# A change to a kernel

A Trainium2 kernel in raw Bass. Each change is traced through the code before it is run; then its result is given, and at the end why.

## The kernel

This version passes the check below. Parts that the changes do not touch are left out, as marked.

~~~python
import concourse.bass as bass
from concourse import mybir
from contextlib import ExitStack
F32 = mybir.dt.float32
F32R = mybir.dt.float32r
BF16 = mybir.dt.bfloat16
U32 = mybir.dt.uint32
ALU = mybir.AluOpType
ACT = mybir.ActivationFunctionType
AX = mybir.AxisListType.X
ds = bass.ds
P = 128
D = 128
TOKENS = 1024
TT = TOKENS // P
# ... lines 16 to 18 left out
EPS = 1e-5
NEG = -1e30
# ... lines 21 to 26 left out
GROUP = 4
# ... lines 28 to 39 left out
E1 = 4
F1 = 512
FB1 = F1 // P
R1 = 256
RB1 = R1 // P
# ... lines 45 to 48 left out
COL_N = [1] * 16 + [RB1, E1 * FB1, E0 * FB0]
# ... lines 50 to 55 left out
        self.sem, self.total = sem, 0
    def at(self, n):
        return self.total + n
# ... lines 59 to 65 left out
        self.ps = ctx.enter_context(nc.psum_tensor("banks", [P, 8, 512], F32))
    def sb(self, name, shape, dtype=F32, ctx=None):
        self.names += 1
        return (ctx or self.ctx).enter_context(self.nc.sbuf_tensor(f"{name}_{self.names}", shape, dtype))
    def sig(self, name, again=False):
        if name not in self.signals:
            self.signals[name] = self.ended.pop() if again and self.ended else \
                Signal(self.ctx.enter_context(self.nc.semaphore(name)))
        return self.signals[name]
# ... lines 75 to 78 left out
    def col(self, name, n=0):
        at = sum(COL_N[:COLS.index(name)]) + n
        return self.cols[:, at:at + 1]
# ... lines 82 to 87 left out
def layernorm_rows(k, src, dst, gain=None, shift=None, twice=False):
    step, rooted = k.sig("norm_step"), k.sig("norm_rooted")
# ... lines 90 to 113 left out
        def _(pool):
            pool.wait_ge(step.sem, variance)
            pool.tensor_tensor(k.stat[:, 2, 0:TT], k.moments[:, 0:TT, 1], k.half[:, 0:TT],
                               ALU.pow).then_inc(rooted.sem, 1)
    rooted.total += 1
def norms_and_clears(k, once, twice, turned, queries_by_row, keys_by_row, values, zeros, mask, peaks):
    S = {name: k.sig("norms_" + name) for name in ("scaled", "rooted", "cleared", "normed", "turned", "kept", "hidden")}
# ... lines 121 to 134 left out
            v.wait_ge(S["rooted"].sem, S["rooted"].at(1))
            for t in range(TT):
                v.tensor_scalar(twice[:, t, :], k.x[:, t, :], k.moments[:, t, 0:1], k.stat[:, 2, t:t + 1], ALU.subtract,
                                ALU.mult).then_inc(S["normed"].sem, 1)
            v.wait_ge(S["turned"].sem, S["turned"].at(4))
# ... lines 140 to 142 left out
            v.wait_ge(S["rooted"].sem, S["rooted"].at(2))
# ... lines 144 to 146 left out
            last.then_inc(S["hidden"].sem, 1)
            v.wait_ge(S["hidden"].sem, S["hidden"].at(1))
            v.tensor_tensor(once[:], once[:], k.row_of_tiles("L0_ffn_o_b", TT), ALU.add).then_inc(S["hidden"].sem, 1)
        @block.tensor
        def _(pe):
            for t in range(TT):
                pe.wait_ge(S["normed"].sem, S["normed"].at(t + 1))
                pe.transpose(k.ps[:, t // 4, t % 4 * P:(t % 4 + 1) * P], twice[:, t, :],
                             k.ident[:]).then_inc(S["turned"].sem, 1)
        @block.scalar
        def _(act):
            act.wait_ge(S["turned"].sem, S["turned"].at(TT))
            act.activation(turned[:, 512:1024], k.ps[:, 1, :], ACT.Identity, bias=k.col("L0_ffn_ln1_b"),
                           scale=k.col("L0_ffn_ln1_w")).then_inc(S["kept"].sem, 1)
        @block.gpsimd
        def _(pool):
            pool.wait_ge(S["scaled"].sem, S["scaled"].at(1))
            pool.tensor_tensor(k.stat[:, 2, 0:TT], root[:, 0, 0:TT], k.half[:, 0:TT], ALU.pow).then_inc(S["rooted"].sem, 1)
            pool.memset(values[:], 0.0).then_inc(S["cleared"].sem, 1)
            pool.wait_ge(S["scaled"].sem, S["scaled"].at(2))
            pool.tensor_tensor(k.shift[:, 0:TT], root[:, 1, 0:TT], k.half[:, 0:TT], ALU.pow).then_inc(S["rooted"].sem, 1)
            pool.memset(mask[:], 0.0).then_inc(S["cleared"].sem, 1)
            pool.memset(peaks[:], NEG).then_inc(S["cleared"].sem, 1)
            pool.wait_ge(S["cleared"].sem, S["cleared"].at(5))
# ... lines 171 to 173 left out
    turned, kept = k.sig("turned"), k.sig("turned_kept")
    with k.nc.Block() as block:
        @block.tensor
        def _(pe):
            for t in range(TT):
                pe.transpose(k.ps[:, t // 4, t % 4 * P:(t % 4 + 1) * P], src[:, t, :],
                             k.ident[:]).then_inc(turned.sem, 1)
        @block.vector
        def _(v):
            v.wait_ge(turned.sem, turned.at(4))
            if gain is None:
                v.tensor_copy(dst[:, 0:512], k.ps[:, 0, :]).then_inc(kept.sem, 1)
            else:
                v.tensor_scalar(dst[:, 0:512], k.ps[:, 0, :], gain, shift, ALU.mult, ALU.add).then_inc(kept.sem, 1)
        @block.scalar
        def _(act):
            act.wait_ge(turned.sem, turned.at(TT))
            if gain is None:
                act.activation(dst[:, 512:1024], k.ps[:, 1, :], ACT.Copy).then_inc(kept.sem, 1)
            else:
                act.activation(dst[:, 512:1024], k.ps[:, 1, :], ACT.Identity, bias=shift,
                               scale=gain).then_inc(kept.sem, 1)
    turned.total += TT
    kept.total += 2
def project_rows(k, src, w, take):
    ready = k.sig("rows_ready")
    with k.nc.Block() as block:
        @block.tensor
        def _(pe):
            for t in range(TT):
                pe.matmul(k.ps[:, t // 4, t % 4 * P:(t % 4 + 1) * P], src[:, t * P:(t + 1) * P], w, start=True,
                          stop=True).then_inc(ready.sem, 1)
        @block.vector
        def _(v):
            v.wait_ge(ready.sem, ready.at(TT))
            take(v, k.ps[:, 0:2, :].rearrange("p b (t d) -> p (b t) d", d=D))
    ready.total += TT
def keep(k, v, instruction):
    k.sig("vector_step").link(v, instruction)
PIECES = CT // PREP + 1
LAG = 3
RING = 3
def slot_attention(k, A):
    nc = k.nc
    W = PREP * P
    N = CT + 1
    S = {name: k.sig("slot_" + name) for name in (
        "constants", "columns", "rows", "squares", "x", "varied", "rooted", "shifted", "normed", "turned", "kept", "keys", "high",
        "low", "scaled", "biases", "bias_kept", "transposed", "arranged", "combined", "combined_kept", "sigma", "x_varied",
        "x_rooted", "x_normed", "spread", "made", "q_varied", "q_rooted", "q_normed", "q_turned", "q_kept", "q_made", "q_high",
        "q_low", "scored", "largest", "bias", "expd", "copied", "inverted", "subbed", "weighed", "weighed_high",
        "valued", "added", "cleared", "counted", "summed", "vsum", "biased", "rows_biased", "updated", "rows_made", "m_varied", "m_rooted",
        "m_normed", "m_turned", "m_kept", "w1_made", "gelu", "w2_made", "p_varied", "p_rooted")}
    loaded = [k.sig(f"context_loaded_{n}") for n in range(PIECES)]
    halves = (range(0, 4), range(4, 8))
    columns = (slice(0, 512), slice(512, 1024))
# ... lines 230 to 234 left out
    def wait(engine, name, n):
        if n > 0:
            engine.wait_ge(S[name].sem, n)
# ... lines 238 to 242 left out
        sb = lambda name, shape, dtype=F32: k.sb(name, shape, dtype, ctx=ctx)
        k_high = sb("k_high", [P, CTX], F32R)
        k_low = sb("k_low", [P, CTX], F32R)
        rows = sb("context_rows", [P, N, D])
        slots = sb("slots", [P, TT, D])
        normed = sb("slots_normed", [P, TT, D])
        turned = sb("slots_turned", [P, TOKENS])
        hidden = sb("slots_hidden", [P, TOKENS])
        update = sb("slots_update", [P, TOKENS])
        q_high = sb("q_high", [P, TOKENS], F32R)
        q_low = sb("q_low", [P, TOKENS], F32R)
        probs = sb("slot_probs", [P, RING, TOKENS])
# ... lines 255 to 264 left out
        bias = sb("slot_key_bias", [P, 1])
# ... lines 266 to 268 left out
        both = sb("slot_row_bias", [P, D])
        bn = sb("slot_bn", [P, TT, 6])
        moments = sb("slot_moments", [P, TT, 2])
# ... lines 272 to 297 left out
                sp.dma_start(k.rows[:], A["rows"].partition_broadcast(P)).then_inc(S["rows"].sem, 16)
# ... lines 299 to 509 left out
                    done("varied", v.tensor_scalar(k.moments[0:r, a:b, 1], k.moments[0:r, a:b, 1], EPS, None, ALU.add))
# ... lines 511 to 514 left out
                    done("shifted", v.scalar_tensor_tensor(out=k.shift[0:r, a:b], in0=k.moments[0:r, a:b, 0], scalar=-1.0,
                                                           in1=k.stat[0:r, 2, a:b], op0=ALU.mult, op1=ALU.mult))
# ... lines 517 to 551 left out
                    done("bias", v.tensor_scalar(small[0:n, r, 1:2], small[0:n, r, 0:1], -SLOT_SCALE, None, ALU.mult))
# ... lines 553 to 702 left out
                            done("counted", pool.tensor_tensor(sums[0:n], sums[0:n], rows[0:n, i, :], ALU.add))
# ... lines 704 to 723 left out
    S = {name: k.sig("parts_" + name) for name in ("laid", "projected", "whole", "high", "low", "zeroed")}
# ... lines 725 to 727 left out
        def _(pool):
            pool.memset(keys_by_row[:, :, :, ONE:ONE + 1].bitcast(F32), 1.0).then_inc(S["laid"].sem, 1)
            pool.memset(values[:, :, :, HD0:HD0 + 1], 1.0).then_inc(S["laid"].sem, 1)
            pool.affine_select(out=mask[:], in_=mask[:], compare_op=ALU.is_ge, fill=NEG, base=0, pattern=[[-1, P]],
                               channel_multiplier=1).then_inc(S["laid"].sem, 1)
            pool.memset(zeros[:], 0.0).then_inc(S["zeroed"].sem, 1)
            pool.wait_ge(S["laid"].sem, S["laid"].at(3))
        @block.sync
        def _(sp):
            sp.wait_ge(S["zeroed"].sem, S["zeroed"].at(1))
            sp.dma_start(sent[0:E0 * CAP, :].rearrange("(p r) d -> p (r d)", p=P), zeros[:]) \
              .then_inc(k.sig("experts_zeroed").sem, 16)
            sp.wait_ge(k.sig("experts_zeroed").sem, 16)
        first = SQUARE.index("L0_ffn_q_w")
        assert SQUARE[first:first + 3] == ["L0_ffn_q_w", "L0_ffn_k_w", "L0_ffn_v_w"]
        halves = (slice(0, 4), slice(4, 8))
# ... lines 744 to 746 left out
        def _(pe):
            for t in range(TT):
                pe.matmul(k.ps[:, t, 0:3 * D], xaT[:, t * P:(t + 1) * P],
                          k.squares[:, first:first + 3, :].rearrange("p n d -> p (n d)"), start=True,
                          stop=True).then_inc(S["projected"].sem, 1)
# ... lines 752 to 810 left out
def causal_attention(k, hidden, xaT, spare, context, sent):
    nc = k.nc
    with ExitStack() as ctx:
# ... lines 814 to 819 left out
        probs = k.sb("causal_probs", [P, 3, GROUP, TOKENS], ctx=ctx)
# ... lines 821 to 828 left out
        S = {name: k.sig("causal_" + name, True) for name in (
            "made", "taken_vector", "taken_scalar", "piece", "peaked", "negated", "selected", "added", "kept",
            "inverted")}
# ... lines 832 to 835 left out
        place = {unit: n for n, unit in enumerate(units)}
        by_vector = [unit for unit in units if unit[0] in ("fill", "back")]
        by_scalar = [unit for unit in units if unit[0] not in ("fill", "back")]
        taken = {unit: ("taken_vector", n + 1) for n, unit in enumerate(by_vector)}
# ... lines 840 to 847 left out
        def wait(engine, name, n):
            if n > 0:
                engine.wait_ge(S[name].sem, S[name].at(n))
# ... lines 851 to 856 left out
        with nc.Block() as block:
# ... lines 858 to 886 left out
                    last.then_inc(S["added"].sem, 1)
# ... lines 888 to 958 left out
                def keep(unit, tile):
                    wait_made(act, unit)
                    act.activation(tile[:].rearrange("p (b c) -> p b c", b=2), slot(unit),
                                   ACT.Copy).then_inc(S["taken_scalar"].sem, 1)
# ... lines 963 to 981 left out
            def _(pool):
                for g in range(NG):
                    for j in range(TT):
                        wait(pool, "taken_scalar", first_score[g, j])
                        diagonal = probs[:, j % 3, :, 0:P]
                        pool.affine_select(out=diagonal, in_=diagonal, compare_op=ALU.is_ge, fill=0.0, base=0,
                                           pattern=[[0, GROUP], [1, P]],
                                           channel_multiplier=-1).then_inc(S["selected"].sem, 1)
def route(k, xt, xtT, router, weights, scatter, gather):
    nc = k.nc
    with ExitStack() as ctx:
        sb = lambda name, shape, dtype=F32: k.sb(name, shape, dtype, ctx=ctx)
        logits = sb("logits", [P, TT, E0])
        best = sb("best", [P, TT, 8])
        place = sb("best_place", [P, TT, 8], U32)
        placef = sb("best_placef", [P, TT, 2])
        probs = sb("router_probs", [P, TT, E0])
        total = sb("router_total", [P, TT, 1])
        chosen = sb("chosen", [P, TT, 2 * E0])
        before = sb("chosen_before", [P, TT + 1, 2 * E0])
# ... lines 1002 to 1006 left out
        expert = sb("expert_number", [P, E0])
# ... lines 1008 to 1010 left out
        with nc.Block() as block:
            @block.gpsimd
            def _(pool):
                pool.iota(expert[:], [[1, E0]], base=0, channel_multiplier=0,
                          allow_small_or_imprecise_dtypes=True).then_inc(made.sem, 1)
                pool.iota(spare[:], [[2 * P, TT], [1, 2]], base=E0 * CAP, channel_multiplier=2,
                          allow_small_or_imprecise_dtypes=True).then_inc(made.sem, 1)
# ... lines 1018 to 1023 left out
            def _(pe):
                pe.wait_ge(k.sig("router_loaded").sem, 16)
                for t in range(TT):
                    pe.matmul(k.ps[:, 0, t * E0:(t + 1) * E0], xtT[:, t * P:(t + 1) * P], router[:], start=True,
                              stop=True).then_inc(ready.sem, 1)
            @block.vector
            def _(v):
                v.wait_ge(ready.sem, ready.at(TT))
                keep(k, v, v.tensor_copy(logits[:].rearrange("p t e -> p (t e)"), k.ps[:, 0, 0:TT * E0]))
                for t in range(TT):
                    keep(k, v, v.max(best[:, t, :], logits[:, t, :]))
                    keep(k, v, v.max_index(place[:, t, :], best[:, t, :], logits[:, t, :]))
                keep(k, v, v.tensor_copy(placef[:], place[:, :, 0:2]))
                keep(k, v, v.tensor_tensor(probs[:], logits[:], best[:, :, 0:1].to_broadcast([P, TT, E0]),
                                           ALU.subtract))
# ... lines 1039 to 1042 left out
            def _(act):
                act.activation(probs[:], probs[:], ACT.Exp).then_inc(exp_s.sem, 1)
# ... lines 1045 to 1060 left out
        with nc.Block() as block:
            @block.tensor
            def _(pe):
                pe.matmul(k.ps[:, 1, 0:TT * 2 * E0], upper[:], chosen[:].rearrange("p t e -> p (t e)"), start=True,
                          stop=False)
                pe.matmul(k.ps[:, 1, 0:TT * 2 * E0], k.ones[:], before[:, 0:TT, :].rearrange("p t e -> p (t e)"),
                          start=False, stop=True).then_inc(ready.sem, 1)
            @block.vector
            def _(v):
                both = lambda tile: tile[:].rearrange("p t (n e) -> p t n e", n=2)
# ... lines 1071 to 1098 left out
def sixteen_experts(k, A, xt, hidden_rows, weights, scatter, gather, sent, back):
    nc = k.nc
    got = nc.dram_tensor("experts_out", [E0 * CAP, D], F32, kind="Internal").ap()
    RING = 4
    S = {name: k.sig("expert_" + name) for name in (
        "sent", "biases", "bias_scaled", "turned", "input", "up", "gelu", "down", "scaled", "stored", "combined", "summed")}
    ROWS_IN = [k.sig(f"expert_rows_{n}") for n in range(E0 // RING)]
    BACK = [k.sig(f"expert_back_{t}") for t in range(TT)]
    LOADED = [k.sig(f"expert_loaded_{r}") for r in range(RING)]
    with ExitStack() as ctx:
        rows = k.sb("expert_rows", [P, E0, D], ctx=ctx)
        inputs = k.sb("expert_inputs_turned", [P, E0, P], ctx=ctx)
        w1 = k.sb("expert_w1", [P, RING, F0], ctx=ctx)
        w2 = k.sb("expert_w2", [P, RING, FB0, D], ctx=ctx)
        b2 = k.sb("expert_b2", [P, E0, D], ctx=ctx)
        hidden = k.sb("expert_hidden", [P, 2, FB0, P], ctx=ctx)
# ... lines 1115 to 1121 left out
            def _(sp):
                for half in range(2):
                    experts = slice(half * E0 // 2, (half + 1) * E0 // 2)
                    sp.dma_start(b2[:, experts, :], A["fc2_b"][experts, :].partition_broadcast(P)) \
                      .then_inc(S["biases"].sem, 16)
                for e in range(RING):
                    load(sp, e, e)
            @block.vector
            def _(v):
                v.wait_ge(S["biases"].sem, 2 * 16)
                v.tensor_scalar(b2[:], b2[:], KEEP, None, ALU.mult).then_inc(S["bias_scaled"].sem, 1)
                v.wait_ge(S["bias_scaled"].sem, S["bias_scaled"].at(1))
                v.tensor_tensor(k.x[:], k.x[:], hidden_rows[:], ALU.add).then_inc(S["summed"].sem, 1)
                for part in (k.zT[:, 0:LAT0], k.zT[:, REST0:KEYS]):
                    v.tensor_scalar(part, part, k.col("L1_xcond_ln1_w"), k.col("L1_xcond_ln1_b"), ALU.mult,
                                    ALU.add).then_inc(S["summed"].sem, 1)
                v.wait_ge(S["summed"].sem, S["summed"].at(3))
            @block.gpsimd
            def _(pool):
                for t in range(TT):
                    for n in range(2):
                        pool.indirect_dma_start(
                            out=sent, out_offset=bass.IndirectOffsetOnAxis(ap=scatter[:, t, n:n + 1], axis=0),
                            in_=xt[:, t, :], in_offset=None).then_inc(S["sent"].sem, 16)
                pool.wait_ge(S["sent"].sem, 2 * TT * 16)
# ... lines 1147 to 1154 left out
        def turn_rows(pe):
            for e in range(E0):
                pe.wait_ge(ROWS_IN[e // RING].sem, 16 * RING)
                pe.transpose(k.ps[:, e // 4, e % 4 * P:(e % 4 + 1) * P], rows[:, e, :], k.ident[:]) \
                  .then_inc(S["turned"].sem, 1)
            pe.wait_ge(S["input"].sem, S["input"].at(4))
        def keep_turned(copy, engine, banks):
            for b in banks:
                engine.wait_ge(S["turned"].sem, S["turned"].at(4 * b + 4))
                copy(inputs[:, 4 * b:4 * b + 4, :].rearrange("p e c -> p (e c)"), k.ps[:, b, :]) \
                    .then_inc(S["input"].sem, 1)
        def tensor_step(pe, e, r, q):
            if isinstance(e, int):
                pe.wait_ge(LOADED[q].sem, (e // RING + 1) * 2 * 16)
            else:
                pe.wait_ge(LOADED[q].sem, (e - q) * (2 * 16 // RING) + 2 * 16)
            if not early(e):
                pe.wait_ge(S["gelu"].sem, S["gelu"].at(-1) + e)
# ... lines 1173 to 1175 left out
            last.then_inc(S["up"].sem, 1)
            if not (isinstance(e, int) and e == 0):
                down(pe, e - 1, 1 - r, (q - 1) % RING)
        def down(pe, e, r, q):
            pe.wait_ge(S["gelu"].sem, S["gelu"].at(1) + e)
# ... lines 1181 to 1185 left out
            last.then_inc(S["down"].sem, 1)
        def vector_step(v, e, r, q):
            v.wait_ge(S["down"].sem, S["down"].at(1) + e)
# ... lines 1189 to 1191 left out
        def scalar_step(act, e, r, q):
            act.wait_ge(S["up"].sem, S["up"].at(1) + e)
            if not early(e):
                act.wait_ge(S["down"].sem, S["down"].at(-1) + e)
            for f in range(FB0):
                last = act.activation(hidden[:, r, f, :], k.ps[:, 4 + r, f * P:(f + 1) * P], ACT.Gelu,
                                      bias=k.cols[:, ds(e * FB0 + sum(COL_N[:-1]) + f, 1)])
            last.then_inc(S["gelu"].sem, 1)
        with nc.Block() as block:
            @block.sync
            def _(sp):
                for e in range(E0):
                    sp.dma_start(rows[:, e, :], sent[e * CAP:(e + 1) * CAP, :])\
                      .then_inc(ROWS_IN[e // RING].sem, 16)
                with sp.Fori(1, E0 // RING) as m:
                    for q in range(RING):
                        sp.wait_ge(S["down"].sem, S["down"].at(q + 1 - RING) + m * RING)
                        load(sp, m * RING + q, q)
            @block.tensor
            def _(pe):
                turn_rows(pe)
                run(pe, tensor_step)
                down(pe, E0 - 1, (E0 - 1) % 2, RING - 1)
# ... lines 1215 to 1226 left out
            def _(act):
                keep_turned(lambda to, bank: act.activation(to, bank, ACT.Copy), act, (2, 3))
                run(act, scalar_step)
            @block.gpsimd
            def _(pool):
                for m in range(E0 // RING):
                    a = m * RING
                    pool.wait_ge(S["scaled"].sem, S["scaled"].at(a + RING))
                    pool.dma_start(got[a * CAP:(a + RING) * CAP, :].rearrange("(e p) d -> p e d", p=CAP),
                                   result[:, a:a + RING, :]).then_inc(S["stored"].sem, 16)
                pool.wait_ge(S["stored"].sem, 16 * E0 // RING)
# ... lines 1238 to 1245 left out
def causal_layer(k, A):
    with ExitStack() as outer:
        hidden = k.sb("hidden", [P, TT, D], ctx=outer)
        normed = k.sb("hidden_normed", [P, TT, D], ctx=outer)
        sent = k.nc.dram_tensor("experts_in", [E0 * CAP + 2 * TOKENS, D], F32, kind="Internal").ap()
        turned = k.sb("hidden_turned", [P, TOKENS], ctx=outer)
        router = k.sb("router", [P, E0], ctx=outer)
        with ExitStack() as ctx:
            context = k.sb("attention_context", [P, TT, D], ctx=ctx)
            with k.nc.Block() as block:
                @block.sync
                def _(sp):
                    sp.dma_start(router[:], A["router0"]).then_inc(k.sig("router_loaded").sem, 16)
            causal_attention(k, hidden, turned, normed, context, sent)
            transpose_rows(k, context, turned)
        def take_output(v, rows):
            keep(k, v, v.tensor_tensor(hidden[:], hidden[:], rows, ALU.add))
        project_rows(k, turned, k.square("L0_ffn_o_w"), take_output)
        layernorm_rows(k, hidden[:], normed[:], gain=k.row("L0_ffn_ln2_w"), shift=k.row("L0_ffn_ln2_b"))
        transpose_rows(k, normed, turned)
        with ExitStack() as ctx:
            weights = k.sb("expert_weights", [P, TT, 2], ctx=ctx)
            scatter = k.sb("scatter_rows", [P, TT, 2], U32, ctx=ctx)
            gather = k.sb("gather_rows", [P, TT, 2], U32, ctx=ctx)
# ... lines 1270 to 1279 stand in the diff
        y = sb("dense_turned", [P, TOKENS])
# ... lines 1281 to 1287 stand in the diff
        logits = sb("dense_logits", [P, TT, 8])
        best = sb("dense_best", [P, TT, 8])
        place = sb("dense_place", [P, TT, 8], U32)
        placef = sb("dense_placef", [P, TT, 2])
        probs = sb("dense_probs", [P, TT, E1])
# ... lines 1293 to 1393 stand in the diff
                                             hidden[:, e % 2, f, t * P:(t + 1) * P], w2[:, e, f, :], start=f == 0,
# ... lines 1395 to 1426 stand in the diff
        layernorm_rows(k, k.x[:], normed[:], twice=True)
        transpose_rows(k, normed, k.zT[:, LAT0:REST0], k.col("L1_xcond_ln2_w"), k.col("L1_xcond_ln2_b"))
    with k.nc.Block() as block:
        @block.vector
        def _(v):
            modulation, lat = k.stat[:, 0, 0:1], k.zT[:, LAT0:REST0]
            keep(k, v, v.tensor_scalar(modulation, k.col("cond_1024"), 1.0, None, ALU.add))
            keep(k, v, v.tensor_scalar(lat, lat, modulation, k.col("cond_1024"), ALU.mult, ALU.add))
PAIRS = H1 // 2
HALVES = 2 * PAIRS
TQ = TT // 2
HALF = TQ * P
BLOCK = 4 * P
BLOCKS = -(-KEYS // BLOCK)
LAST = BLOCKS - 1
TILES = KEYS // P
# ... lines 1443 to 1486 left out
                    order += [("add", h - 1, i) for i in tiles_of(LAST)]
                    order.append(("evacuate", h - 1))
            elif s == LAST:
                adds = [("add", h, i) for i in tiles_of(s - 1)]
# ... lines 1491 to 1499 left out
                order += produce + [("add", h, i) for i in tiles_of(s - 1)]
# ... lines 1501 to 1511 left out
    order += [("add", h, i) for i in tiles_of(LAST)]
# ... lines 1513 to 1515 left out
def perceiver_attention(k, A, rows):
    nc = k.nc
    S = {name: k.sig("pair_" + name, True) for name in (
        "cleared", "weights_even", "weights_odd", "wo_even", "wo_odd", "made", "expd", "high", "low", "valued", "qhigh", "qlow", "shifted", "filled", "peaked",
        "largest", "negated", "added", "summed", "pooled", "denominated", "inverted", "evacuated", "scaled", "joined")}
# ... lines 1521 to 1523 left out
    place = {e: n for n, e in enumerate(entries)}
# ... lines 1525 to 1541 left out
    with ExitStack() as ctx:
# ... lines 1543 to 1549 left out
        probs = k.sb("pair_probs", [P, 2, 4, 2, HALF], ctx=ctx)
        total = k.sb("pair_total", [P, 2, HALF], ctx=ctx)
# ... lines 1552 to 1565 left out
        def wait(engine, name, n):
            if n > 0:
                engine.wait_ge(S[name].sem, S[name].at(n))
# ... lines 1569 to 1588 left out
            def _(v):
                v.memset(one_rows[:].bitcast(F32), 0.0).then_inc(S["cleared"].sem, 1)
                v.memset(peak[:], 0.0).then_inc(S["cleared"].sem, 1)
                wait(v, "cleared", 2)
                for row in (0, HD1):
                    v.memset(one_rows[row:row + 1].bitcast(F32), 1.0).then_inc(S["cleared"].sem, 1)
                wait(v, "cleared", 4)
        with nc.Block() as block:
# ... lines 1597 to 1614 left out
            def _(pe):
# ... lines 1616 to 1669 left out
                def scores(e, h, i, f):
# ... lines 1671 to 1677 left out
                    r, columns = ring_of(h // 2, i // 4), slice(i % 4 * P, i % 4 * P + n)
# ... lines 1679 to 1800 left out
            def _(v):
                def read_fill(f):
                    h, b, t = f[1:]
                    if h == 0:
                        wait(v, "filled", 2 * fill_number[f] + 2)
                        v.reduce_max(peaks[:, :, t, b], first_banks(f)[:, :, 0:width(b)],
                                     axis=AX).then_inc(S["peaked"].sem, 2)
                        return
                    for head in range(2):
# ... lines 1810 to 1812 left out
                        v.reduce_max(peaks[:, head, t, b:b + 1], fill_bank(f, head)[:, 0:width(b)],
                                     axis=AX).then_inc(S["peaked"].sem, 1)
                def add_sums(e, h, s, part):
# ... lines 1816 to 1818 left out
                    if s == 0 and part == "first":
                        if h:
                            wait(v, "pooled", number["pool", h - 1, LAST, "second"])
                        v.tensor_copy(total[:], probs_of(h, i)).then_inc(S["summed"].sem, 1)
                        return
                    wait(v, "summed", number[e] - 1)
                    both = slice(0, 1 if part == "second" and s < LAST else 2)
                    v.tensor_tensor(total[0:n, both], total[0:n, both], probs_of(h, i)[0:n, both],
                                    ALU.add).then_inc(S["summed"].sem, 1)
                for e in order:
                    if e[0] == "queries":
                        h = e[1]
                        wait(v, "qhigh", number[e])
                        v.tensor_tensor(q_low[h % 2][:], slot(e)[:, 0, :], q_high[h % 2][:].bitcast(F32),
                                        ALU.subtract).then_inc(S["qlow"].sem, 1)
                    elif e[0] == "produce":
                        kg, kb = e[1:3]
                        if kg is not None:
                            wait(v, "high", highs[e])
                            r = ring_of(kg, kb)
                            v.tensor_tensor(k_low[:, r, 0:width(kb)], slot(e)[:, 0, 0:width(kb)],
                                            k_high[:, r, 0:width(kb)].bitcast(F32), ALU.subtract).then_inc(S["low"].sem, 1)
# ... lines 1841 to 1845 left out
                    elif e[0] == "peak":
# ... lines 1847 to 1850 left out
                        v.reduce_max(peak_columns, peaks[:], axis=AX).then_inc(S["largest"].sem, 1)
                        wait(v, "largest", h + 1)
                        v.tensor_scalar(peak_columns, peak_columns, -1.0, None, ALU.mult).then_inc(S["negated"].sem, 1)
                    elif e[0] == "sum":
                        add_sums(e, *e[1:])
                    elif e[0] == "invert":
# ... lines 1857 to 1859 left out
                        v.reciprocal(part, part).then_inc(S["inverted"].sem, 1)
# ... lines 1861 to 1869 left out
            def _(pool):
                def add_sums(e, h, s, part):
# ... lines 1872 to 1876 left out
                    if s == LAST and part == "second":
                        wait(pool, "summed", number["sum", h, LAST, "second"])
                        wait(pool, "pooled", n - 1)
                        pool.tensor_tensor(pooled[:, 1:3], pooled[:, 1:3], total[:], ALU.add).then_inc(S["pooled"].sem, 1)
                        return
                    wait(pool, "summed", number["sum", h, s, "second"])
                    if s == LAST:
                        wait(pool, "expd", scored[h, 4 * s + 1])
# ... lines 1885 to 1888 left out
                    if part == "second":
                        wait(pool, "expd", scored[h, 4 * s + 3])
# ... lines 1891 to 1894 left out
                    wait(pool, "expd", scored[h, 4 * s + 2])
# ... lines 1896 to 1903 left out
                for e in order:
                    if e[0] == "pool":
                        add_sums(e, *e[1:])
                    elif e[0] == "scale":
# ... lines 1908 to 1910 left out
                        pool.tensor_tensor(raw[:], raw[:], inverse[:], ALU.mult).then_inc(S["scaled"].sem, 1)
def build(nc, A, out, stages=(1, 2, 3, 4)):
    with ExitStack() as ctx:
        k = Core(nc, ctx)
        k.cols = k.sb("column_parameters", [P, sum(COL_N)])
        k.ident = k.sb("identity", [P, P])
        k.ones = k.sb("ones", [P, P])
        k.half = k.sb("minus_half", [P, CT])
        k.stat = k.sb("row_statistics", [P, 3, CT + 1])
        k.bn = k.sb("row_bn_stats", [P, CT + 1, 6])
        k.moments = k.sb("row_moments", [P, CT + 1, 2])
        k.shift = k.sb("row_shift", [P, CT + 1])
        k.x = k.sb("x_rows", [P, TT, D])
        k.zT = k.sb("keys_normed_turned", [P, KEYS])
        with ExitStack() as first:
            k.rows = k.sb("row_parameters", [P, len(ROWS), D], ctx=first)
            k.squares = k.sb("square_weights", [P, len(SQUARE), D], ctx=first)
            slot_attention(k, A)
            if 2 in stages:
                causal_layer(k, A)
        if 3 in stages:
# ... lines 1932 to 1944 stand in the diff
    from concourse.bass_utils import run_bass_kernel_spmd
    a = {name: np.asarray(value) for name, value in inputs.items()}
    def heads(w, n):
        t = w.reshape(n, HD1, D).transpose(0, 2, 1)
        return np.concatenate([t, t], axis=2)
    laid = {
        "x": a["x"],
        "ctx_1024": a["ctx_1024"],
        "cols": np.concatenate([a[name].reshape(n, P) for name, n in zip(COLS, COL_N)]).T,
        "rows": np.stack([a[name].reshape(D) for name in ROWS]),
        "squares": np.stack([a[name] for name in SQUARE], axis=1),
        "router0": a["L0_ffn_router_w"],
        "fc1": a["L0_ffn_fc1_w"],
        "fc2": a["L0_ffn_fc2_w"].reshape(E0, FB0, P, D).transpose(0, 2, 1, 3),
        "fc2_b": a["L0_ffn_fc2_b"],
        "wq": heads(a["L1_xcond_Wq"], H1),
        "wk": a["L1_xcond_Wkv"][0:H1 * HD1].reshape(H1 // 2, 2 * HD1, D).transpose(0, 2, 1),
        "wv": a["L1_xcond_Wkv"][H1 * HD1:].reshape(H1 // 2, 2 * HD1, D).transpose(0, 2, 1),
        "wo": np.concatenate([a["L1_xcond_Wo"].T.reshape(H1, HD1, D)] * 2, axis=1),
# ... lines 1964 to 1981 left out
~~~

## The check

Each version is built for the chip and then run in the instruction-level simulator with its race detector on. The run must end, and the outputs must be finite and agree with the reference within bounds. A version can fail by a data race, a semaphore race, a deadlock, NaN or inf, wrong values, a read of memory that it has not written, or a refusal by the build. The simulator fills memory that was never written with NaN and refuses most reads of bytes that still belong to an earlier tile. The race detector takes semaphore waits and drains, with what follows from them, as order. Queue order serves between TensorE's matmuls and transposes, except in the row-tile case below; on another engine it does not order a compute instruction's write after an earlier compute instruction's read, whatever the distance. It also counts as data races, when nothing orders them, two engines on one PSUM bank and 32-partition quadrant, reads included; two matmuls from different row tiles of one tiling mode into one bank and quadrant; and two Pool instructions in which different Q7 cores both read or both write the same 16 partitions, the cores being counted from each operand's start partition. A wait on an engine's compute instruction covers its earlier compute instructions. Most reads of SBUF or PSUM bytes last written under another tensor's name are refused, padding included.

## Change 1, to the kernel above

~~~diff
--- before.py
+++ after.py
@@ -1270,10 +1270,17 @@
             back = k.sb("experts_back", [P, TT, 2, D], ctx=ctx)
             route(k, normed, turned, router, weights, scatter, gather)
             sixteen_experts(k, A, normed, hidden, weights, scatter, gather, sent, back)
-def dense_experts(k, A):
+def dense_experts(k, A, out):
     nc = k.nc
-    S = {name: k.sig("dense_" + name) for name in (
-        "loaded", "router_up", "router_gelu", "router_down", "up", "gelu", "down", "added", "counted")}
+    S = {name: k.sig("dense_" + name, True) for name in (
+        "router_loaded", "up_loaded", "down_loaded", "numbered", "varied", "rooted", "normed", "turned", "kept_scalar",
+        "kept_vector", "router_up", "router_gelu", "router_down", "taken", "shifted", "expd", "up", "gelu", "down", "added",
+        "stored")}
+    halves = (range(0, TT // 2), range(TT // 2, TT))
+    columns = (slice(0, 512), slice(512, 1024))
+    def wait(engine, name, n):
+        if n > 0:
+            engine.wait_ge(S[name].sem, S[name].at(n))
     with ExitStack() as ctx:
         sb = lambda name, shape, dtype=F32: k.sb(name, shape, dtype, ctx=ctx)
         normed = sb("dense_normed", [P, TT, D])
@@ -1281,7 +1288,7 @@
         rw1 = sb("router_w1", [P, R1])
         rw2 = sb("router_w2", [P, RB1, E1])
         rb2 = sb("router_b2", [P, E1])
-        be2 = sb("dense_b2", [E1, D])
+        be2 = sb("dense_b2", [P, E1, D])
         w1 = sb("dense_w1", [P, E1, F1])
         w2 = sb("dense_w2", [P, E1, FB1, D])
         hidden = sb("dense_hidden", [P, 2, FB1, TOKENS])
@@ -1293,101 +1300,39 @@
         total = sb("dense_total", [P, TT, 1])
         chosen = sb("dense_chosen", [P, 2, TT, E1])
         expert = sb("dense_expert", [P, E1])
-        weights_t = sb("dense_weights_turned", [E1, TOKENS])
+        both = lambda tile: tile.rearrange("p (b c) -> p b c", b=2)
         with nc.Block() as block:
             @block.sync
             def _(sp):
-                for tile, source in ((rw1[:], A["rW1"]), (rw2[:], A["rW2"]),
-                                     (rb2[:], A["rb2"][0].partition_broadcast(P)), (be2[:], A["be2"]),
-                                     (w1[:], A["We1"].rearrange("e d f -> d e f")),
-                                     (w2[:], A["We2"].rearrange("e p f d -> p e f d"))):
-                    sp.dma_start(tile, source).then_inc(S["loaded"].sem, 16)
-            @block.gpsimd
-            def _(pool):
-                pool.iota(expert[:], [[1, E1]], base=0, channel_multiplier=0,
-                          allow_small_or_imprecise_dtypes=True).then_inc(S["counted"].sem, 1)
-        layernorm_rows(k, k.x[:], normed[:])
-        transpose_rows(k, normed, y)
-        LOADED = 6 * 16
-        with nc.Block() as block:
+                for tile, source in ((rw1[:], A["rW1"]), (rw2[:], A["rW2"]), (rb2[:], A["rb2"][0].partition_broadcast(P)),
+                                     (be2[:], A["be2"].partition_broadcast(P))):
+                    sp.dma_start(tile, source).then_inc(S["router_loaded"].sem, 16)
+                sp.dma_start(w1[:], A["We1"].rearrange("e d f -> d e f")).then_inc(S["up_loaded"].sem, 16)
+                sp.dma_start(w2[:], A["We2"].rearrange("e p f d -> p e f d")).then_inc(S["down_loaded"].sem, 16)
+                rows = out[0].rearrange("(t p) d -> p t d", p=P)
+                for t in range(0, TT, 2):
+                    wait(sp, "added", TT * (E1 - 1) + t + 2)
+                    sp.dma_start(rows[:, t:t + 2, :], k.x[:, t:t + 2, :]).then_inc(S["stored"].sem, 16)
+                wait(sp, "stored", 16 * TT // 2)
             @block.tensor
             def _(pe):
-                pe.wait_ge(S["loaded"].sem, LOADED)
-                for f in range(RB1):
+                def up(e, f):
+                    n = FB1 * e + f
+                    if n < 2:
+                        wait(pe, "router_gelu", n + 1)
+                    else:
+                        wait(pe, "gelu", n - 1)
                     for c in range(2):
-                        pe.matmul(k.ps[:, 2 * f + c, :], rw1[:, f * P:(f + 1) * P], y[:, c * 512:(c + 1) * 512],
-                                  start=True, stop=True).then_inc(S["router_up"].sem, 1)
-                pe.wait_ge(S["router_gelu"].sem, RB1)
-                for t in range(TT):
-                    for f in range(RB1):
-                        last = pe.matmul(k.ps[:, 4, t * E1:(t + 1) * E1], hidden[:, 0, f, t * P:(t + 1) * P],
-                                         rw2[:, f, :], start=f == 0, stop=f == RB1 - 1)
-                last.then_inc(S["router_down"].sem, 1)
-            @block.scalar
-            def _(act):
-                for f in range(RB1):
-                    act.wait_ge(S["router_up"].sem, 2 * f + 2)
-                    act.activation(hidden[:, 0, f, :].rearrange("p (b c) -> p b c", b=2), k.ps[:, 2 * f:2 * f + 2, :],
-                                   ACT.Gelu, bias=k.col("L1_ffn_rb1", f)).then_inc(S["router_gelu"].sem, 1)
-            @block.vector
-            def _(v):
-                keep(k, v, v.memset(logits[:], NEG))
-                v.wait_ge(S["loaded"].sem, LOADED)
-                v.wait_ge(S["router_down"].sem, 1)
-                keep(k, v, v.tensor_tensor(logits[:, :, 0:E1],
-                                           k.ps[:, 4, 0:TT * E1].rearrange("p (t e) -> p t e", e=E1),
-                                           rb2[:].unsqueeze(1).to_broadcast([P, TT, E1]), ALU.add))
-                for t in range(TT):
-                    keep(k, v, v.max(best[:, t, :], logits[:, t, :]))
-                    keep(k, v, v.max_index(place[:, t, :], best[:, t, :], logits[:, t, :]))
-                keep(k, v, v.tensor_copy(placef[:], place[:, :, 0:2]))
-                keep(k, v, v.tensor_tensor(probs[:], logits[:, :, 0:E1], best[:, :, 0:1].to_broadcast([P, TT, E1]),
-                                           ALU.subtract))
-                for n in range(2):
-                    keep(k, v, v.tensor_tensor(chosen[:, n], expert[:].unsqueeze(1).to_broadcast([P, TT, E1]),
-                                               placef[:, :, n:n + 1].to_broadcast([P, TT, E1]), ALU.is_equal))
-                keep(k, v, v.tensor_tensor(chosen[:, 0], chosen[:, 0], chosen[:, 1], ALU.add))
-        with nc.Block() as block:
-            @block.scalar
-            def _(act):
-                act.activation(probs[:], probs[:], ACT.Exp).then_inc(S["counted"].sem, 1)
-            @block.vector
-            def _(v):
-                v.wait_ge(S["counted"].sem, 2)
-                keep(k, v, v.reduce_sum(total[:].squeeze(2), probs[:], axis=AX))
-                keep(k, v, v.reciprocal(total[:], total[:]))
-                keep(k, v, v.tensor_tensor(probs[:], probs[:], total[:].to_broadcast([P, TT, E1]), ALU.mult))
-                keep(k, v, v.tensor_tensor(probs[:], probs[:], chosen[:, 0], ALU.mult))
-        with nc.Block() as block:
-            @block.tensor
-            def _(pe):
-                for t in range(TT):
-                    pe.transpose(k.ps[0:E1, t // 4, t % 4 * P:(t % 4 + 1) * P], probs[:, t, :],
-                                 k.ident[:]).then_inc(S["down"].sem, 1)
-            @block.vector
-            def _(v):
-                v.wait_ge(S["down"].sem, TT)
-                keep(k, v, v.tensor_copy(weights_t[:].rearrange("e (b c) -> e b c", b=2), k.ps[0:E1, 0:2, :]))
-        S["down"].total += TT
-        def take_bias(v, rows):
-            keep(k, v, v.tensor_tensor(k.x[:], k.x[:], rows, ALU.add))
-        project_rows(k, weights_t, be2[:], take_bias)
-        with nc.Block() as block:
-            @block.tensor
-            def _(pe):
-                def up(e):
-                    for f in range(FB1):
-                        n = FB1 * e + f
-                        if n >= 2:
-                            pe.wait_ge(S["gelu"].sem, n - 1)
-                        for c in range(2):
-                            last = pe.matmul(k.ps[:, 2 * (f % 2) + c, :], w1[:, e, f * P:(f + 1) * P],
-                                             y[:, c * 512:(c + 1) * 512], start=True, stop=True)
-                        last.then_inc(S["up"].sem, 1)
+                        last = pe.matmul(k.ps[:, 2 * (f % 2) + c, :], w1[:, e, f * P:(f + 1) * P], y[:, columns[c]], start=True,
+                                         stop=True)
+                    last.then_inc(S["up"].sem, 1)
                 def down(e):
-                    pe.wait_ge(S["gelu"].sem, FB1 * (e + 1))
+                    wait(pe, "gelu", FB1 * (e + 1))
+                    if e == 0:
+                        wait(pe, "down_loaded", 16)
+                        wait(pe, "taken", 1)
                     if e >= 2:
-                        pe.wait_ge(S["added"].sem, TT * (e - 1))
+                        wait(pe, "added", TT * (e - 1))
                     for t in range(TT):
                         for f in range(FB1):
                             last = pe.matmul(k.ps[:, 4 + 2 * (e % 2) + t // 4, t % 4 * P:(t % 4 + 1) * P],
@@ -1395,32 +1340,121 @@
                                              stop=f == FB1 - 1)
                         if t % 4 == 3:
                             last.then_inc(S["down"].sem, 1)
-                up(0)
+                for h in range(2):
+                    wait(pe, "normed", h + 1)
+                    for t in halves[h]:
+                        last = pe.transpose(k.ps[:, 6 + h, t % 4 * P:(t % 4 + 1) * P], normed[:, t, :], k.ident[:])
+                    last.then_inc(S["turned"].sem, 1)
+                wait(pe, "router_loaded", 4 * 16)
+                for c in range(2):
+                    wait(pe, ("kept_scalar", "kept_vector")[c], 1)
+                    for f in range(RB1):
+                        pe.matmul(k.ps[:, 2 * f + c, :], rw1[:, f * P:(f + 1) * P], y[:, columns[c]], start=True,
+                                  stop=True).then_inc(S["router_up"].sem, 1)
+                wait(pe, "up_loaded", 16)
+                up(0, 0)
+                wait(pe, "router_gelu", RB1)
+                for t in range(TT):
+                    for f in range(RB1):
+                        last = pe.matmul(k.ps[:, 4, t * E1:(t + 1) * E1], hidden[:, 1, f, t * P:(t + 1) * P], rw2[:, f, :],
+                                         start=f == 0, stop=f == RB1 - 1)
+                last.then_inc(S["router_down"].sem, 1)
+                for f in range(1, FB1):
+                    up(0, f)
                 for e in range(1, E1):
-                    up(e)
+                    for f in range(FB1):
+                        up(e, f)
                     down(e - 1)
                 down(E1 - 1)
             @block.scalar
             def _(act):
+                wait(act, "turned", 1)
+                act.activation(y[:, columns[0]], k.ps[:, 6, :], ACT.Copy).then_inc(S["kept_scalar"].sem, 1)
+                for f in range(RB1):
+                    wait(act, "router_up", RB1 + f + 1)
+                    act.activation(both(hidden[:, 1, f, :]), k.ps[:, 2 * f:2 * f + 2, :], ACT.Gelu,
+                                   bias=k.col("L1_ffn_rb1", f)).then_inc(S["router_gelu"].sem, 1)
                 for e in range(E1):
+                    if e == 1:
+                        wait(act, "router_down", 1)
+                    if e == 2:
+                        wait(act, "shifted", 1)
+                        act.activation(probs[:], probs[:], ACT.Exp).then_inc(S["expd"].sem, 1)
                     for f in range(FB1):
-                        act.wait_ge(S["up"].sem, FB1 * e + f + 1)
+                        wait(act, "up", FB1 * e + f + 1)
                         if e >= 2:
-                            act.wait_ge(S["down"].sem, S["down"].at(2 * (e - 1)))
-                        act.activation(hidden[:, e % 2, f, :].rearrange("p (b c) -> p b c", b=2),
-                                       k.ps[:, 2 * (f % 2):2 * (f % 2) + 2, :], ACT.Gelu,
+                            wait(act, "down", 2 * (e - 1))
+                        act.activation(both(hidden[:, e % 2, f, :]), k.ps[:, 2 * (f % 2):2 * (f % 2) + 2, :], ACT.Gelu,
                                        bias=k.col("L1_ffn_be1", e * FB1 + f)).then_inc(S["gelu"].sem, 1)
             @block.vector
             def _(v):
+                for h in range(2):
+                    a, b = halves[h][0], halves[h][-1] + 1
+                    for t in halves[h]:
+                        last = v.bn_stats(k.bn[:, t, :], k.x[:, t, :])
+                    keep(k, v, last)
+                    for t in halves[h]:
+                        last = v.bn_aggr(k.moments[:, t, :], k.bn[:, t, :])
+                    keep(k, v, last)
+                    v.tensor_scalar(k.moments[:, a:b, 1], k.moments[:, a:b, 1], EPS, None, ALU.add).then_inc(S["varied"].sem, 1)
+                for h in range(2):
+                    wait(v, "rooted", h + 1)
+                    for t in halves[h]:
+                        last = v.tensor_scalar(normed[:, t, :], k.x[:, t, :], k.moments[:, t, 0:1], k.stat[:, 2, t:t + 1],
+                                               ALU.subtract, ALU.mult)
+                    last.then_inc(S["normed"].sem, 1)
+                keep(k, v, v.memset(logits[:], NEG))
+                wait(v, "turned", 2)
+                v.tensor_copy(y[:, columns[1]], k.ps[:, 7, :]).then_inc(S["kept_vector"].sem, 1)
+                wait(v, "router_loaded", 4 * 16)
+                wait(v, "router_down", 1)
+                last = v.tensor_tensor(logits[:, :, 0:E1], k.ps[:, 4, 0:TT * E1].rearrange("p (t e) -> p t e", e=E1),
+                                       rb2[:].unsqueeze(1).to_broadcast([P, TT, E1]), ALU.add)
+                last.then_inc(S["taken"].sem, 1)
+                wait(v, "taken", 1)
+                for t in range(TT):
+                    last = v.max(best[:, t, :], logits[:, t, :])
+                keep(k, v, last)
+                v.tensor_tensor(probs[:], logits[:, :, 0:E1], best[:, :, 0:1].to_broadcast([P, TT, E1]),
+                                ALU.subtract).then_inc(S["shifted"].sem, 1)
+                for t in range(TT):
+                    last = v.max_index(place[:, t, :], best[:, t, :], logits[:, t, :])
+                keep(k, v, last)
+                keep(k, v, v.tensor_copy(placef[:], place[:, :, 0:2]))
+                wait(v, "numbered", 1)
+                for n in range(2):
+                    last = v.tensor_tensor(chosen[:, n], expert[:].unsqueeze(1).to_broadcast([P, TT, E1]),
+                                           placef[:, :, n:n + 1].to_broadcast([P, TT, E1]), ALU.is_equal)
+                keep(k, v, last)
+                keep(k, v, v.tensor_tensor(chosen[:, 0], chosen[:, 0], chosen[:, 1], ALU.add))
+                wait(v, "expd", 1)
+                keep(k, v, v.reduce_sum(total[:].squeeze(2), probs[:], axis=AX))
+                keep(k, v, v.reciprocal(total[:], total[:]))
+                keep(k, v, v.tensor_tensor(probs[:], probs[:], total[:].to_broadcast([P, TT, E1]), ALU.mult))
+                keep(k, v, v.tensor_tensor(probs[:], probs[:], chosen[:, 0], ALU.mult))
                 for e in range(E1):
                     for t in range(TT):
-                        v.wait_ge(S["down"].sem, S["down"].at(2 * e + t // 4 + 1))
+                        last = v.scalar_tensor_tensor(out=k.x[:, t, :], in0=be2[:, e, :], scalar=probs[:, t, e:e + 1],
+                                                      in1=k.x[:, t, :], op0=ALU.mult, op1=ALU.add)
+                    keep(k, v, last)
+                for e in range(E1):
+                    for t in range(TT):
+                        wait(v, "down", 2 * e + t // 4 + 1)
                         if e:
-                            v.wait_ge(S["added"].sem, TT * (e - 1) + t + 1)
+                            wait(v, "added", TT * (e - 1) + t + 1)
                         v.scalar_tensor_tensor(out=k.x[:, t, :],
                                                in0=k.ps[:, 4 + 2 * (e % 2) + t // 4, t % 4 * P:(t % 4 + 1) * P],
                                                scalar=probs[:, t, e:e + 1], in1=k.x[:, t, :], op0=ALU.mult,
                                                op1=ALU.add).then_inc(S["added"].sem, 1)
+            @block.gpsimd
+            def _(pool):
+                pool.iota(expert[:], [[1, E1]], base=0, channel_multiplier=0,
+                          allow_small_or_imprecise_dtypes=True).then_inc(S["numbered"].sem, 1)
+                for h in range(2):
+                    a, b = halves[h][0], halves[h][-1] + 1
+                    wait(pool, "varied", h + 1)
+                    pool.tensor_tensor(k.stat[:, 2, a:b], k.moments[:, a:b, 1], k.half[:, 0:b - a],
+                                       ALU.pow).then_inc(S["rooted"].sem, 1)
 def latents_turned(k):
     with ExitStack() as ctx:
         normed = k.sb("latents_normed", [P, TT, D], ctx=ctx)
@@ -1932,13 +1966,7 @@
             latents_turned(k)
             perceiver_attention(k, A, k.x)
         if 4 in stages:
-            dense_experts(k, A)
-        stored = k.sig("stored")
-        with nc.Block() as block:
-            @block.sync
-            def _(sp):
-                sp.dma_start(out[0].rearrange("(t p) d -> p t d", p=P), k.x[:]).then_inc(stored.sem, 16)
-                sp.wait_ge(stored.sem, 16)
+            dense_experts(k, A, out)
 def kernel(**inputs):
     import numpy as np
     import concourse.bacc as bacc
~~~

### Trace

1. Hunks.
- Hunk 1: `dense_experts` takes `out`; 21 signals through `k.sig(..., True)`; helper `wait` uses `.at(n)`.
- Hunk 2: `be2` grows from [4, 128] to [128, 4, 128].
- Hunk 3: `weights_t`, `layernorm_rows`, `transpose_rows`, `project_rows` and four blocks go; loads split over three semaphores; SP stores `k.x` in four DMAs; `up(e, f)`; `down` gains two waits.
- Hunk 4: transposes into banks 6, 7; router into banks 0-3 and 4, using `hidden[:, 1]`; layernorm, softmax and bias inline on VectorE; pow on Pool.
- Hunk 5: the final store block goes.

2. Signals. Reused signals come from `self.ended.pop()` and carry a `total`; every new wait goes through `S[name].at(n)`, so offsets are honoured. The code that fills `ended` and `link` are left out. `router_loaded` counts four DMAs and both waiters ask `4 * 16` = 64, the full count. `up_loaded` and `down_loaded` have one DMA each, waited at 16; `stored` at 16·8//2 = 64 for four DMAs. `taken` gets one increment and two waiters. `kept_scalar` and `kept_vector` are separate, so each signal has a single producer.

3. Layernorm, h=0 tiles 0-3, h=1 tiles 4-7. `bn_stats` writes `k.bn`, `keep`; `bn_aggr` writes `k.moments`, `keep`; the EPS add raises `varied` to 1, then 2. Pool waits `varied` h+1 and writes `k.stat[:, 2, 0:4]`, then `4:8`, from `k.half[:, 0:4]`. Do the two Pool instructions clash across cores? All operands start at partition 0, so core k holds the same 16 partitions in both, and the `iota` likewise. VectorE waits `rooted` h+1, which follows `varied` h+1 and so covers the means of that half. While Pool reads `moments[:, 0:4, 1]`, VectorE writes tiles 4-7, other bytes. The removed call had no gain, no shift and no `twice`, matching (x − mean)·(var + EPS)^half.

4. Banks 6 and 7. PE waits `normed` h+1 and transposes into bank 6+h. ScalarE reads bank 6 after `turned` 1 while PE may write bank 7: different banks. VectorE reads bank 7 after `turned` 2. The next PE write there is `down(1)`: bank 4+2+t//4 = 6, 7. PE has by then waited `kept_scalar` 1 and `kept_vector` 1, so both reads are finished.

5. Router up. Order of increments: (c0,f0) bank 0 →1, (c0,f1) bank 2 →2, (c1,f0) bank 1 →3, (c1,f1) bank 3 →4. ScalarE f=0 waits RB1+0+1 = 3 and reads banks 0-1; PE may be writing bank 3 only. f=1 waits 4 and reads banks 2-3. Each matmul reads `y[:, columns[c]]` behind the matching `kept` wait.

6. `up`. n=0 waits `router_gelu` 1 and overwrites banks 0-1, while ScalarE may read 2-3. n=1 waits `router_gelu` 2 for banks 2-3. n=2 waits `gelu` 1 (reader of banks 0-1 for n=0); n=9 (e=2, f=1) waits 8, the gelu of n=7 on banks 2-3; n=15 waits 14, that of n=13. `w1` is covered by `wait(pe, "up_loaded", 16)` before `up(0, 0)`.

7. Router down and bank 4. After `wait(pe, "router_gelu", RB1)` PE reads `hidden[:, 1, 0:2]`. Groups t=0..7 open and close one after another in columns 4t..4t+3; the Trainium skill, "PSUM — Partial Sum Buffer", states that a group's first matmul clears bits and not data, so finished groups survive. VectorE reads bank 4 after `router_down` 1. Can `down(0)` overwrite bank 4 during that read? `wait(pe, "taken", 1)` stops it. One PSUM input and a broadcast SBUF input are legal for that add.

8. `hidden` reuse. Expert 1's gelus overwrite `hidden[:, 1]`, which the router's matmuls read: `wait(act, "router_down", 1)` at e=1 orders them, and also covers the earlier ScalarE writes through `router_gelu` 2. Expert 2 overwrites slot 0 after `down` 2 (end of `down(0)`); expert 3 slot 1 after `down` 4. `down(e)` waits `gelu` 4(e+1).

9. `logits` and `probs`. The memset has `keep`; the add is followed by `wait(v, "taken", 1)`; the max loop writes distinct `best[:, t]`, with `keep` on the last covering the earlier ones. The subtract raises `shifted`; ScalarE waits it before the in-place Exp; VectorE waits `expd` before `reduce_sum`. `max_index` reads `best` and `logits`, which the subtract only reads. `chosen[:, 0]` and `chosen[:, 1]` are disjoint; `expert` is read behind `numbered` 1.

10. Deadlock question: the Exp sits late, at e=2 in ScalarE's stream. It needs the gelus of experts 0-1, thus `up` 8, issued by PE before `down(0)`; and `shifted`, needing only `router_down`. PE order: up(0), up(1), down(0), up(2), down(1), up(3), down(2), down(3). `down(0)` needs `gelu` 4 and `taken`. ScalarE e=2 needs `up` 9 and `down` 2, both before `down(1)`. e=3 needs `up` 13 and `down` 4. PE first depends on `added` at `down(2)` (8), which needs `expd` and `down` 2, both earlier. `down(3)` waits 16, needing `down` 4. No cycle forms.

11. Writes to `k.x`. The bias loop is the first in-place write; earlier readers are `bn_stats` and the normalising `tensor_scalar`, both covered by later `keep` waits on VectorE, starting with the memset's. Each e writes distinct tiles, and `keep` separates the experts and precedes the accumulate loop. `be2` arrives under `router_loaded` 64; `in0`, `in1` and the pointer scalar all start at partition 0. The value added is Σ probs[t,e]·be2[e], the product that the removed `project_rows` formed. Accumulate: e=1, t=0 waits `down` 3 and `added` 1; e=3, t=7 waits `down` 8 and `added` 24. At e=0, t=0 VectorE reads bank 4 after `down` 1 while PE writes bank 5.

12. Stores. t=0 waits 24+0+2 = 26, the adds of expert 3 for tiles 0, 1 (25, 26); t=6 waits 32, the final count 4·8. Later adds touch other tiles, and the DRAM rows are disjoint. The layout `(t p) d -> p t d` is unchanged.

13. Removed blocks and space. Waits that went with them (`loaded`, `counted`, `turned`, `rows_ready`, block ends) are replaced in steps 2-12. `be2` adds 1,536 bytes per partition and `weights_t` frees 4,096. `A["be2"].partition_broadcast(P)` gives [128, 4, 128] from a [4, 128] source, fitting the tile. Semaphore count rises by up to 12 names, less `stored` and reuse; the total against the pool cannot be formed from the printed lines.

14. Weighing. No printed access is left unordered, no wait cycle appears, and the arithmetic matches. The riskiest new access is `down(0)` writing bank 4 over the router logits, closed by `wait(pe, "taken", 1)`; next is the slot-1 overwrite, closed by `wait(act, "router_down", 1)`. Residual risk lies in the semaphore count and signal reuse. The version should pass.

Verdict before the run: it passes the check (chance of passing: 80 in 100).

### Result

The version passed the check. It also gave the right result on a Trainium2 chip.

## Why change 1 passed

A near version failed with a data race:

~~~text
PsumBankConflict: PSUM bank conflict (core 0): DVE READ(banks) and the earlier PE WRITE(banks) both use PSUM bank 4, partitions 0-31, and nothing orders them: the earlier instruction is PE instruction #15116 and engine DVE is only synchronized with PE instructions through #15104.
Prior Instruction I-41980 :  PE Matmult out=[dt.float32@banks_set+2432:[[4096, 128], [1, 128]]] in=[dt.float32@dense_w2_118_set+384:[[2048, 128], [1, 128]], dt.float32@dense_hidden_119_set+3456:[[8192, 128], [1, 128]]] start_tensor_calc=False stop_tensor_calc=True tile_size=(128, 128) tile_position=(0, 0)  update:S[slot_kept]++1
[cut]
~~~

From that version to this one:

~~~diff
--- before.py
+++ after.py
@@ -1339,5 +1339,6 @@
                                              hidden[:, e % 2, f, t * P:(t + 1) * P], w2[:, e, f, :], start=f == 0,
                                              stop=f == FB1 - 1)
-                        last.then_inc(S["down"].sem, 1)
+                        if t % 4 == 3:
+                            last.then_inc(S["down"].sem, 1)
                 for h in range(2):
                     wait(pe, "normed", h + 1)
@@ -1383,5 +1384,5 @@
                         wait(act, "up", FB1 * e + f + 1)
                         if e >= 2:
-                            wait(act, "down", TT * (e - 1))
+                            wait(act, "down", 2 * (e - 1))
                         act.activation(both(hidden[:, e % 2, f, :]), k.ps[:, 2 * (f % 2):2 * (f % 2) + 2, :], ACT.Gelu,
                                        bias=k.col("L1_ffn_be1", e * FB1 + f)).then_inc(S["gelu"].sem, 1)
@@ -1439,5 +1440,5 @@
                 for e in range(E1):
                     for t in range(TT):
-                        wait(v, "down", TT * e + t + 1)
+                        wait(v, "down", 2 * e + t // 4 + 1)
                         if e:
                             wait(v, "added", TT * (e - 1) + t + 1)
~~~

The tightest place is the hand-over of `down(e)`'s results, where four token tiles share one PSUM bank: `k.ps[:, 4 + 2 * (e % 2) + t // 4, ...]`. The deciding rule is in the Trainium skill, "PSUM — Partial Sum Buffer": two engines on one bank and quadrant collide even at disjoint columns. The message applies the same rule.

The near version raised `down` after every tile and waited `TT * e + t + 1`, so VectorE could read tile 0 while TensorE still wrote tiles 1-3 of bank 4. The message's offsets decode as follows:
- 2432 = 4·512 + 384: bank 4, tile 3.
- `dense_w2` 384: e=0, f=3.
- `dense_hidden` 3456 = 3·1024 + 384: f=3, tile 3.

This is tile 3's last matmul in `down(0)`. #15116 − #15104 = 12 fits three tiles of four matmuls, so the reader is likely the accumulate of e=0, t=0.

Here `if t % 4 == 3:` raises `down` once per finished bank, and `wait(v, "down", 2 * e + t // 4 + 1)` holds VectorE until its bank is complete, while TensorE fills the next one. The kernel before the change had the same pairing. `wait(pe, "added", TT * (e - 1))` guards the banks' reuse. The near version on a chip: not run.

The trace in hindsight. Step 11 decided the point that the near version broke: "VectorE reads bank 4 after `down` 1 while PE writes bank 5". It gave this one sentence, never quoted `if t % 4 == 3:`, and step 14 ranked the `taken` wait as riskier. Step 10 used `down(2)`'s wait on `added` 8 for the deadlock question alone, though it also guards banks 4-5. Steps 2, 9 and 11 rested on left-out lines (`ended`, `link`), step 3 on the left-out body of `layernorm_rows`, and step 13 on the unprinted shape of `A["be2"]`. The pass settles these and the semaphore count.

To carry over. Where several matmul outputs share a PSUM bank and quadrant and another engine reads them, check that the increment the reader waits for comes after the last write to that bank and quadrant, or that the later writes there wait for the read. Disjoint columns in one bank and quadrant do not make the accesses safe.
